# Re-timing of the fast attention path's software pipeline: shared PSUM bank assignment, spread of next-batch scores, and per-engine order of stack loads, projections, residual and second layernorm

A Trainium2 kernel in raw Bass, reviewed for correctness before it was run.

## The reference

~~~python
import numpy as np
import jax
import jax.numpy as jnp
def _softmax(x, axis=-1):
    return jax.nn.softmax(x, axis=axis)
def _gelu(x):
    return jax.nn.gelu(x, approximate=True)
def _silu(x):
    return jax.nn.silu(x)
def _sigmoid(x):
    return jax.nn.sigmoid(x)
def _layernorm(x, axis=-1, eps=1e-05):
    m = jnp.mean(x, axis=axis, keepdims=True)
    v = jnp.var(x, axis=axis, keepdims=True)
    return (x - m) / jnp.sqrt(v + eps)
def _scatter_add(tgt, idx, src, axis=0):
    return tgt.at[idx].add(src)
def _segment_sum(src, seg, n):
    return jax.ops.segment_sum(src, seg, n)
kernel_name = 'mk_xattn_ffn_d1_seqx_r4_313192'
def setup_inputs(seed: int=0):
    np.random.seed(seed)
    _w = jnp.asarray
    def _rec_inputs():
        import jax
        import jax.numpy as jnp
        _rk = jax.random.key(seed)
        x = -0.0002928 + 1 * jax.random.normal(jax.random.fold_in(_rk, 1), (8, 512, 256), jnp.float32)
        _lenS = 512 - jax.random.randint(jax.random.fold_in(_rk, 7), (8,), 0, max(1, 512 // 4) + 1, jnp.int32)
        _lenS2 = 1024 - jax.random.randint(jax.random.fold_in(_rk, 8), (8,), 0, max(1, 1024 // 4) + 1, jnp.int32)
        _ctx_1024P = jax.random.normal(jax.random.fold_in(_rk, 11), (8, 16, 256), jnp.float32)
        _ctx_1024c = jax.random.dirichlet(jax.random.fold_in(_rk, 511), 0.3 * jnp.ones((16,), jnp.float32), (8, 1024))
        _ctx_1024t = jnp.einsum('bsk,bkd->bsd', _ctx_1024c, _ctx_1024P)
        _ctx_1024t = _ctx_1024t * jax.lax.rsqrt(jnp.mean(jnp.square(_ctx_1024t)) + 1e-12) * 0.953939
        ctx_1024 = -1.39393e-06 + 0.999914 * (_ctx_1024t + 0.3 * jax.random.normal(jax.random.fold_in(_rk, 611), (8, 1024, 256), jnp.float32))
        _validS = jnp.arange(512)[None, :] < _lenS[:, None]
        _validS2 = jnp.arange(1024)[None, :] < _lenS2[:, None]
        _causal = jnp.tril(jnp.ones((512, 512), dtype=bool))
        mask_BxSxS2_bk1 = jnp.broadcast_to(_validS2[:, None, :], (8, 512, 1024))
        return (x, ctx_1024, mask_BxSxS2_bk1)
    x, ctx_1024, mask_BxSxS2_bk1 = _rec_inputs()
    def _L0_xattn_setup():
        import jax, jax.numpy as jnp
        import numpy as np
        B, TQ, TK, D, H = (2, 512, 512, 256, 16)
        key = jax.random.key(seed)
        ks = jax.random.split(key, 8)
        s = 1.0 / np.sqrt(D)
        x_q = jax.random.normal(ks[0], (B, TQ, D), jnp.float32)
        x_k = jax.random.normal(ks[1], (B, TK, D), jnp.float32)
        x_v = jax.random.normal(ks[2], (B, TK, D), jnp.float32)
        causal = jnp.triu(jnp.ones((TQ, TK), jnp.bool_), k=1)
        attn_mask = jnp.broadcast_to(causal, (B, TQ, TK))
        Wq = jax.random.normal(ks[3], (D, D), jnp.float32) * s
        Wk = jax.random.normal(ks[4], (D, D), jnp.float32) * s
        Wv = jax.random.normal(ks[5], (D, D), jnp.float32) * s
        Wo = jax.random.normal(ks[6], (D, D), jnp.float32) * s
        z = jnp.zeros((D,), jnp.float32)
        return {'x_q': x_q, 'x_k': x_k, 'x_v': x_v, 'attn_mask': attn_mask, 'Wq': Wq, 'bq': z, 'Wk': Wk, 'bk': z, 'Wv': Wv, 'bv': z, 'Wo': Wo, 'bo': z, 'n_heads': H}
    _L0_xattn_all = _L0_xattn_setup()
    _L0_xattn_in = {k: v for k, v in _L0_xattn_all.items() if k in ('Wq', 'bq', 'Wk', 'bk', 'Wv', 'bv', 'Wo', 'bo')}
    del _L0_xattn_all
    def _L0_ffn_setup():
        import jax, jax.numpy as jnp
        import numpy as np
        D = 256
        E = 12
        HS = 2 * D
        HR = 3 * D
        TAU = 1.5
        def _geglu(h):
            a, g = jnp.split(h, 2, axis=-1)
            return a * jax.nn.gelu(g, approximate=False)
        key = jax.random.key(seed)
        ks = jax.random.split(key, 12)
        def xavier(k, shape):
            fan_in, fan_out = (shape[-2], shape[-1])
            lim = jnp.sqrt(6.0 / (fan_in + fan_out))
            return jax.random.uniform(k, shape, jnp.float32, -lim, lim)
        x = jax.random.normal(ks[0], (2, 256, D), jnp.float32)
        Ws1 = xavier(ks[1], (D, 2 * HS))
        bs1 = jnp.zeros((2 * HS,), jnp.float32)
        Ws2 = xavier(ks[2], (HS, D))
        bs2 = jnp.zeros((D,), jnp.float32)
        We1 = xavier(ks[3], (E, D, 2 * HR))
        be1 = jnp.zeros((E, 2 * HR), jnp.float32)
        We2 = xavier(ks[4], (E, HR, D))
        be2 = jnp.zeros((E, D), jnp.float32)
        Wr = xavier(ks[5], (D, E))
        br = jnp.zeros((E,), jnp.float32)
        return {'x': x, 'Ws1': Ws1, 'bs1': bs1, 'Ws2': Ws2, 'bs2': bs2, 'We1': We1, 'be1': be1, 'We2': We2, 'be2': be2, 'Wr': Wr, 'br': br}
    _L0_ffn_all = _L0_ffn_setup()
    _L0_ffn_in = {k: v for k, v in _L0_ffn_all.items() if k in ('Ws1', 'bs1', 'Ws2', 'bs2', 'We1', 'be1', 'We2', 'be2', 'Wr', 'br')}
    del _L0_ffn_all
    return {'x': x, 'ctx_1024': ctx_1024, 'mask_BxSxS2_bk1': mask_BxSxS2_bk1, 'L0_xattn_Wq': _L0_xattn_in['Wq'], 'L0_xattn_bq': _L0_xattn_in['bq'], 'L0_xattn_Wk': _L0_xattn_in['Wk'], 'L0_xattn_bk': _L0_xattn_in['bk'], 'L0_xattn_Wv': _L0_xattn_in['Wv'], 'L0_xattn_bv': _L0_xattn_in['bv'], 'L0_xattn_Wo': _L0_xattn_in['Wo'], 'L0_xattn_bo': _L0_xattn_in['bo'], 'L0_ffn_Ws1': _L0_ffn_in['Ws1'], 'L0_ffn_bs1': _L0_ffn_in['bs1'], 'L0_ffn_Ws2': _L0_ffn_in['Ws2'], 'L0_ffn_bs2': _L0_ffn_in['bs2'], 'L0_ffn_We1': _L0_ffn_in['We1'], 'L0_ffn_be1': _L0_ffn_in['be1'], 'L0_ffn_We2': _L0_ffn_in['We2'], 'L0_ffn_be2': _L0_ffn_in['be2'], 'L0_ffn_Wr': _L0_ffn_in['Wr'], 'L0_ffn_br': _L0_ffn_in['br']}
def reference(x, ctx_1024, mask_BxSxS2_bk1, L0_xattn_Wq, L0_xattn_bq, L0_xattn_Wk, L0_xattn_bk, L0_xattn_Wv, L0_xattn_bv, L0_xattn_Wo, L0_xattn_bo, L0_ffn_Ws1, L0_ffn_bs1, L0_ffn_Ws2, L0_ffn_bs2, L0_ffn_We1, L0_ffn_be1, L0_ffn_We2, L0_ffn_be2, L0_ffn_Wr, L0_ffn_br):
    import jax
    import jax.numpy as jnp
    def _L0_xattn_ref(x_q, x_k, x_v, attn_mask, Wq, bq, Wk, bk, Wv, bv, Wo, bo, n_heads):
        import jax, jax.numpy as jnp
        import numpy as np
        B, TQ, TK, D, H = (2, 512, 512, 256, 16)
        Bv, Tq, Dm = x_q.shape
        Tk = x_k.shape[1]
        dh = Dm // n_heads
        Q = (jnp.einsum('btd,od->bto', x_q, Wq) + bq).reshape(Bv, Tq, n_heads, dh).transpose(0, 2, 1, 3)
        K = (jnp.einsum('btd,od->bto', x_k, Wk) + bk).reshape(Bv, Tk, n_heads, dh).transpose(0, 2, 1, 3)
        V = (jnp.einsum('btd,od->bto', x_v, Wv) + bv).reshape(Bv, Tk, n_heads, dh).transpose(0, 2, 1, 3)
        scale = 1.0 / np.sqrt(dh).astype(np.float32)
        scores = jnp.einsum('bhqd,bhkd->bhqk', Q, K) * scale
        scores = jnp.where(attn_mask[:, None, :, :], -jnp.inf, scores)
        A = jax.nn.softmax(scores, axis=-1)
        out = jnp.einsum('bhqk,bhkd->bhqd', A, V)
        out = out.transpose(0, 2, 1, 3).reshape(Bv, Tq, Dm)
        return jnp.einsum('btd,od->bto', out, Wo) + bo
    def _L0_ffn_ref(x, Ws1, bs1, Ws2, bs2, We1, be1, We2, be2, Wr, br):
        import jax, jax.numpy as jnp
        import numpy as np
        D = 256
        E = 12
        HS = 2 * D
        HR = 3 * D
        TAU = 1.5
        def _geglu(h):
            a, g = jnp.split(h, 2, axis=-1)
            return a * jax.nn.gelu(g, approximate=False)
        B, T, Dm = x.shape
        xf = x.reshape(-1, Dm)
        ys = _geglu(xf @ Ws1 + bs1) @ Ws2 + bs2
        logits = (xf @ Wr + br) / TAU
        top_val, top_idx = jax.lax.top_k(logits, 2)
        top_w = jax.nn.softmax(top_val, axis=-1)
        onehot = jax.nn.one_hot(top_idx, E, dtype=x.dtype)
        w = jnp.einsum('nke,nk->ne', onehot, top_w)
        h = jnp.einsum('nd,edh->enh', xf, We1) + be1[:, None, :]
        act = _geglu(h)
        yE = jnp.einsum('enh,ehd->end', act, We2) + be2[:, None, :]
        yr = jnp.einsum('end,ne->nd', yE, w)
        return (ys + yr).reshape(B, T, Dm)
    x = x + _L0_xattn_ref(_layernorm(x, axis=-1), ctx_1024, ctx_1024, mask_BxSxS2_bk1, L0_xattn_Wq, L0_xattn_bq, L0_xattn_Wk, L0_xattn_bk, L0_xattn_Wv, L0_xattn_bv, L0_xattn_Wo, L0_xattn_bo, 16)
    x = x + _L0_ffn_ref(_layernorm(x, axis=-1), L0_ffn_Ws1, L0_ffn_bs1, L0_ffn_Ws2, L0_ffn_bs2, L0_ffn_We1, L0_ffn_be1, L0_ffn_We2, L0_ffn_be2, L0_ffn_Wr, L0_ffn_br)
    return x
_drawn_inputs = setup_inputs
def setup_inputs(seed=0):
    import zlib
    import numpy as np
    out = dict(_drawn_inputs(seed))
    spreads = {'L0_xattn_bq': (0.0, 0.1),
     'L0_xattn_bk': (0.0, 0.1),
     'L0_xattn_bv': (0.0, 0.1),
     'L0_xattn_bo': (0.0, 0.1),
     'L0_ffn_bs1': (0.0, 0.1),
     'L0_ffn_bs2': (0.0, 0.1),
     'L0_ffn_be1': (0.0, 0.1),
     'L0_ffn_be2': (0.0, 0.1),
     'L0_ffn_br': (0.0, 0.1)}
    factors = {}
    for name, (base, spread) in spreads.items():
        noise = np.random.default_rng([zlib.crc32(name.encode()), seed]).standard_normal(out[name].shape)
        drawn = base * np.exp(spread * noise) if base else spread * noise
        out[name] = jnp.asarray(drawn.astype(out[name].dtype))
    for name, factor in factors.items():
        out[name] = (out[name] * factor).astype(out[name].dtype)
    return out
~~~

## The kernel before

This version passed the check below.

Parts that the change does not touch are left out, as marked.

~~~python
import concourse.bass as bass
from concourse import mybir
from contextlib import ExitStack
FP32, FP16, BF16 = mybir.dt.float32, mybir.dt.float16, mybir.dt.bfloat16
I32, U32, U8 = mybir.dt.int32, mybir.dt.uint32, mybir.dt.uint8
ALU, ACT, AX = mybir.AluOpType, mybir.ActivationFunctionType, mybir.AxisListType
P = 128
B, TQ, TK, D = 8, 512, 1024, 256
H, DH = 16, 16
LEFT = 2
QT = TQ // P
DT = D // P
N = B * TQ
NT = N // P
KC = 256
NPAIR = H // 2
PARTS = 4
GROUPS = H // 4
E, HS, HR = 12, 512, 768
TAU = 1.5
EPS = 1e-5
MASKED = -60000.0
MASK_ROWS = 14
NEG = -1e30
class Path:
    ONCE = ("cleared", "extras", "began")
    LEFT_OVER = ("scattered", "rows_out")
    ONLY_MASKED = ("mask_loaded", "mask_ready", "negm", "odd_last")
    def __init__(self, nc, ctx, name, chunks, buffers, masked, before=None):
        self.name, self.chunks, self.buffers, self.masked = name, chunks, buffers, masked
        c = len(chunks)
        self.nc_ = c
        self.per = dict(
            x_loaded=16, ctx_loaded=16 * c, res_loaded=16, mask_loaded=16, mask_ready=1,
            ln1_link=2, ve1=1, rstd1=1, xn_ready=1, xT_mm=2, xTh=2, xTl=2, q_mm=2, qf=2, qh=2, ql=2,
# ... lines 36 to 41 left out
            picks_ready=1, rank_mm=1, place_link=5, scattered=16 * 2 * QT, rows_out=1, words_loaded=32, summed=QT - 1, odd_link=2,
            odd_last=1, worst=1, began=1, cleared=1, extras=16 * 2 * (buffers + max(buffers, c)))
        if before is None:
            self.passed = ctx.enter_context(nc.semaphore(f"{name}_passed"))
            self.sem = {n: ctx.enter_context(nc.semaphore(f"{name}_{n}")) for n in self.per}
            self.ahead = dict(self.per, scattered=0)
        else:
            self.passed, self.sem = before.passed, before.sem
            self.ahead = {n: before.ahead[n] + before.per[n] * (0 if n in self.ONLY_MASKED else 1 if n in self.ONCE else
                                                                B - LEFT if n in self.LEFT_OVER else B)
                          for n in self.per}
    def start_ahead(self, eng):
        for n, s in self.sem.items():
            if self.ahead[n]:
                eng.sem_inc(s, self.ahead[n])
    def until(self, eng, name, count, alone=False):
        if isinstance(count, int) and count <= 0:
            return
        eng.wait_ge(self.sem[name], count + self.ahead[name])
        if alone and not isinstance(count, int):
            eng.sem_inc(self.passed, 1)
    def of(self, name, b, k):
        return b * self.per[name] + k
MISC = dict(oX3=1, cT=0, xT0=1, xT1=0, onT0=1, onT1=0, oX0=1, K=0, O0=1, O1=0, Q0=1, Q1=0,
            mT=1, oX1=0, x2T0=1, x2T1=0, oX2=1, V=0, R=1, rank=1, odd=0)
def attention(nc, path, io, keep, scratch):
    ctx = ExitStack()
    C, NB, general = path.nc_, path.buffers, path.masked
    sem, until, of, sem_per = path.sem, path.until, path.of, path.per
    def sb(name, shape, dt):
        return ctx.enter_context(nc.sbuf_tensor(f"{path.name}_{name}", shape, dt))
    xbuf = sb("xbuf", [P, QT, D], FP32)
    xres = sb("xres", [P, QT, D], FP32)
    xn = sb("xn", [P, QT, D], FP32)
    stats = sb("stats", [P, QT, 6], FP32)
    mv = sb("mv", [P, QT, 2], FP32)
    rstd = sb("rstd", [P, QT], FP32)
    xTh = sb("xTh", [P, DT, TQ], FP16)
    xTl = sb("xTl", [P, DT, TQ], FP16)
    qf = sb("qf", [P, DT, TQ], FP32)
    qh = sb("qh", [P, DT, TQ], FP16)
    ql = sb("ql", [P, DT, TQ], FP16)
    cbuf = sb("cbuf", [P, 2, D], FP32)
    cTh = sb("cTh", [P, DT, KC], FP16)
    cTl = sb("cTl", [P, DT, KC], FP16)
    kf = sb("kf", [P, DT, KC], FP32)
    kh = sb("kh", [P, DT, KC], FP16)
    kl = sb("kl", [P, DT, KC], FP16)
# ... lines 90 to 92 left out
    V = [sb(f"V{u}", [P, 2, H, 32], FP32) for u in range(nk)]
    NPT = 4 if general else 8
    PT = sb("PT", [P, NPT, TQ], FP32)
# ... lines 96 to 120 left out
    pos = sb("pos", [P, 2, QT], I32)
    if not general:
        WORDS, LASTW = TK // 4, KC // 4
        words = sb("words", [P, QT, WORDS], I32)
        sums = sb("sums", [P, WORDS], I32)
        shown = sb("shown", [P, LASTW], I32)
        shown4 = sb("shown4", [P, LASTW], I32)
        diff = sb("diff", [P, WORDS], I32)
        worst = sb("worst", [P, WORDS], I32)
        most = sb("most", [P, 1], FP32)
        odd_row = sb("odd_row", [P, 1], FP32)
    if general:
        mask8 = sb("mask8", [P, QT, TK], U8)
        maskb = sb("maskb", [P, QT, TK], BF16)
    psS = [ctx.enter_context(nc.psum_tensor(f"{path.name}_psS{i}", [P, 512], FP32)) for i in range(2)]
    psT = [ctx.enter_context(nc.psum_tensor(f"{path.name}_psT{i}", [P, 512], FP32)) for i in range(2)]
    psV = [ctx.enter_context(nc.psum_tensor(f"{path.name}_psV{i}", [P, 512], FP32)) for i in range(2)]
    psM = [ctx.enter_context(nc.psum_tensor(f"{path.name}_psM{i}", [P, 512], FP32)) for i in range(2)]
    qstk, kstk = scratch["qstk"], scratch["kstk"]
    x_v = io["x"].rearrange("b (t p) d -> b p t d", p=P)
    c_v = io["ctx"].rearrange("b (c t p) d -> b c p t d", p=P, t=2)
    m_v = io["mask"].rearrange("b (t p) k -> b p t k", p=P)
    UNITS = 2 * C * GROUPS
    SCORES = (0, 0, 6, 7, 7, 7, 5, 0)
    def kv(u, c):
        return c if general else u
    def batches(eng, body):
        if general:
            with eng.Fori(0, B) as b:
                body(b, 0)
            return
        body(0, 0)
        body(1, 1)
        with eng.Fori(0, (B - 4) // 2) as pair:
            body(pair * 2 + 2, 0)
            body(pair * 2 + 3, 1)
        body(B - 2, 0)
        body(B - 1, 1)
    def first(b):
        return isinstance(b, int) and b == 0
    def left_over(b):
        return not general and isinstance(b, int) and b >= B - LEFT
    def early(b):
        return isinstance(b, int) and b < 2
    def follows(b, n):
        return not isinstance(b, int) or b + n < B
    nc.disable_value_cache = general
    block = ctx.enter_context(nc.Block())
    @block.sync
    def _(sp):
# ... lines 171 to 182 left out
        def write_q(b):
            until_sp("qs_loaded", of("qs_loaded", b, 0))
            for part, (tile, done) in enumerate(((qh, "qh"), (ql, "ql"))):
                until_sp(done, of(done, b, DT))
                sp.dma_start(qstk[part].rearrange("(o p) q -> p o q", p=P), tile[:]).then_inc(sem["qstk_w"], 16)
        def stack_q(b, u):
            until_sp("qstk_w", of("qstk_w", b, 32))
            until_sp("st_mm", of("st_mm", b - NB + 1, 0))
# ... lines 191 to 197 left out
        def write_k(b, i):
            n = sem_per["kz_loaded"] // C
            until_sp("kz_loaded", of("kz_loaded", b, n * i))
            for part, (tile, done) in enumerate(((kh, "kh"), (kl, "kl"))):
                until_sp(done, of(done, b, i + 1))
                sp.dma_start(kstk[part].rearrange("(o p) k -> p o k", p=P), tile[:]).then_inc(sem["kstk_w"], 16)
        def stack_k(b, u, i):
            until_sp("kstk_w", of("kstk_w", b, 32 * (i + 1)))
            until_sp("st_mm", of("st_mm", b - NB + 1, 0))
# ... lines 207 to 216 left out
        def extra_rows():
            until_sp("cleared", 1)
            for j in range(2):
# ... lines 220 to 223 left out
                for tile in Kz:
                    sp.dma_start(tile[r:r + DH, :, j, :],
                                 scratch["k_rows"].unsqueeze(1).to_broadcast([DH, NPAIR, KC])).then_inc(sem["extras"], 16)
        def max_rows(b, u):
            until_sp("mT_ready", of("mT_ready", b, 1))
            until_sp("m_rows", of("m_rows", b, 0))
            sp.dma_start(scratch["max_rows"], mT16[:]).then_inc(sem["m_saved"], 16)
            until_sp("m_saved", of("m_saved", b, 16))
            for j in range(2):
                sp.dma_start(Qs[u][64 * j + 48:64 * j + 49, :, :],
                             scratch["max_rows"].rearrange("(o t j) q -> j o t q", j=2, o=1)[j])\
                    .then_inc(sem["m_rows"], 16)
        def save_xn2(b):
# ... lines 237 to 243 left out
        if general:
            extra_rows()
            until_sp("extras", sem_per["extras"])
            with sp.Fori(0, B) as b:
                until_sp("st_mm", of("st_mm", b, 0))
                sp.dma_start(mask8[:], m_v[b]).then_inc(sem["mask_loaded"], 16)
                load_x(b)
                for i in range(C):
                    load_ctx(b, i)
                    if i == 0:
                        load_res(b)
                        write_q(b)
                        stack_q(b, 0)
                    write_k(b, i)
                    stack_k(b, 0, i)
                max_rows(b, 0)
                save_xn2(b)
            until_sp("xn2_saved", of("xn2_saved", B, 0))
            return
        load_x(0)
        load_ctx(0, 0)
        extra_rows()
        load_x(1)
        load_ctx(1, 0)
        until_sp("extras", sem_per["extras"])
        for b in range(2):
            write_k(b, 0)
            write_q(b)
            if b == 0:
                stack_k(b, b, 0)
                stack_q(b, b)
        max_rows(0, 0)
        def slot(b, u):
            if follows(b, 2):
                load_x(b + 2)
                load_ctx(b + 2, 0)
            if follows(b, 1):
                stack_q(b + 1, 1 - u)
                stack_k(b + 1, 1 - u, 0)
            load_words(b)
            if follows(b, 2):
                write_k(b + 2, 0)
                write_q(b + 2)
            if not first(b):
                save_xn2(b - 1)
            load_res(b)
            if follows(b, 1):
                max_rows(b + 1, 1 - u)
        batches(sp, slot)
        save_xn2(B - 1)
        until_sp("xn2_saved", of("xn2_saved", B, 0))
    @block.tensor
    def _(pe):
        held = [None, None]
        ahead = dict(b=None, u=0, n=0, left=0)
        def start_scores(b, u, n, count):
            ahead.update(b=b, u=u, n=n, left=count)
        def one_score():
            if ahead["left"]:
                scores(ahead["b"], ahead["u"], ahead["n"])
                ahead.update(n=ahead["n"] + 1, left=ahead["left"] - 1)
        def misc(what, b, reader, k=1):
            bank = MISC[what]
            if held[bank]:
                until(pe, *held[bank])
            held[bank] = (reader, of(reader, b, k))
            return psM[bank]
        def transposes(what, b, src, done, reader):
            for dt in range(DT):
                ps = misc(f"{what}{dt}", b, reader, dt + 1)
                for t in range(QT):
# ... lines 315 to 328 left out
        def xT(b):
            until(pe, "xn_ready", of("xn_ready", b, 1))
            transposes("xT", b, xn, "xT_mm", "xTl")
        def cT(b, i):
            until(pe, "ctx_loaded", of("ctx_loaded", b, 16 * (i + 1)))
            ps = misc("cT", b, "cTl", i + 1)
            for dt in range(DT):
                for t in range(2):
                    mm = nc.tensor.transpose(ps[:, dt * KC + t * P:dt * KC + (t + 1) * P],
                                             cbuf[:, t, dt * P:(dt + 1) * P], keep["ident"][:])
            mm.then_inc(sem["cT_mm"], 1)
        def q_proj(b):
            until(pe, "xTl", of("xTl", b, 2))
            for o in range(DT):
# ... lines 343 to 370 left out
        def stacks_ready(b):
            until(pe, "qs_loaded", of("qs_loaded", b + 1, 0))
            until(pe, "kz_loaded", of("kz_loaded", b + 1, 0))
            if first(b) or general:
                until(pe, "extras", sem_per["extras"])
            if general:
                until(pe, "mask_ready", of("mask_ready", b, 1))
        def mT(b):
            if C == 1:
                until(pe, "max_done", of("max_done", b, 32))
            else:
                until(pe, "negm", of("negm", b, 1))
            ps = misc("mT", b, "mT_ready")
            for t in range(QT):
                mm = nc.tensor.transpose(ps[0:H, t * P:(t + 1) * P], negm[:, t, :], keep["ident"][:])
# ... lines 386 to 421 left out
        def o_proj(b):
            until(pe, "onTl", of("onTl", b, 2))
            for k in range(2):
# ... lines 425 to 430 left out
                mm.then_inc(sem["o_mm"], 1)
        def x2T(b):
            until(pe, "xn2_ready", of("xn2_ready", b, 1))
            transposes("x2T", b, xn2, "x2T_mm", "x2l")
        def router(b):
            until(pe, "x2l", of("x2l", b, 2))
# ... lines 437 to 441 left out
            mm.then_inc(sem["r_mm"], 1)
        def rank(b):
            until(pe, "picks_ready", of("picks_ready", b, 1))
            ps = misc("rank", b, "place_link", 2)
            for t in range(QT + 1):
                for s in range(min(t + 1, QT)):
# ... lines 448 to 453 left out
        if general:
            with pe.Fori(0, B) as b:
                held[:] = last_of(b - 1)
                xT(b)
                for i in range(C):
                    cT(b, i)
                    if i == 0:
                        q_proj(b)
                    k_proj(b, i)
                    v_proj(b, i)
                stacks_ready(b)
                for n in range(32 * C):
                    scores(b, 0, n)
                mT(b)
                for k in range(UNITS):
                    for i in range(4):
# ... lines 470 to 474 left out
                o_proj(b)
                x2T(b)
                router(b)
                rank(b)
            return
        for b in range(2):
            xT(b)
            cT(b, 0)
            k_proj(b, 0)
            q_proj(b)
            v_proj(b, 0)
        stacks_ready(0)
        for n in range(32):
            scores(0, 0, n)
        mT(0)
        for bank in held:
            until(pe, *bank)
        def slot(b, u):
            if not isinstance(b, int) or b == B - 2:
                held[:] = [("v_ready", of("v_ready", b + 1, 1)), ("rt_link", of("rt_link", b - 2, 1))]
            for i in range(4):
                scores_T(b, u, i)
            for k in range(UNITS):
                if k == 2 and follows(b, 1):
                    stacks_ready(b + 1)
                if follows(b, 1):
                    start_scores(b + 1, 1 - u, sum(SCORES[:k]), SCORES[k])
                for i in range(4):
                    if k + 1 < UNITS:
                        scores_T(b, u, 4 * (k + 1) + i)
                    one_score()
                weighted(b, u, k)
                one_score()
                if k == 0 and not early(b):
                    rank(b - 2)
                if k == 0 and not first(b):
                    oX(b - 1, 3)
                if k == 0 and follows(b, 2):
                    cT(b + 2, 0)
                if k == 1 and follows(b, 2):
                    xT(b + 2)
                if k == 2 and not first(b):
                    onT(b - 1)
                if k == 3:
                    oX(b, 0)
                if k == 3 and follows(b, 2):
                    k_proj(b + 2, 0)
                if k == 4 and not first(b):
                    o_proj(b - 1)
                if k == 5 and follows(b, 2):
                    q_proj(b + 2)
                while ahead["left"]:
                    one_score()
                if k == 6 and follows(b, 1):
                    mT(b + 1)
                if k == 6:
                    oX(b, 1)
                if k == 6 and not first(b):
                    x2T(b - 1)
            oX(b, 2)
            if follows(b, 2):
                v_proj(b + 2, 0)
            if not first(b):
                router(b - 1)
        batches(pe, slot)
        rank(B - 2)
        oX(B - 1, 3)
        onT(B - 1)
        o_proj(B - 1)
        x2T(B - 1)
        router(B - 1)
        until(pe, "odd_last", 2)
        nc.tensor.matmul(misc("odd", B - 1, "odd_last", 1)[0:1, 0:1], odd_row[:], keep["ones32"][:], start=True,
                         stop=True).then_inc(sem["odd_last"], 1)
        rank(B - 1)
    @block.scalar
    def _(act):
        def high(what, dst, b, after, done, n=DT):
            for dt in range(n):
                until(act, after, of(after, b, dt + 1))
                nc.scalar.activation(dst[:, dt, :], psM[MISC[f"{what}{dt}"]][:], ACT.Copy).then_inc(sem[done], 1)
        def xT_high(b):
            until(act, "q_mm", of("q_mm", b, 0))
            high("xT", xTh, b, "xT_mm", "xTh")
        def cT_high(b, i):
            until(act, "v_mm", of("v_mm", b, i))
            until(act, "cT_mm", of("cT_mm", b, i + 1))
            nc.scalar.activation(cTh[:].rearrange("p a k -> p (a k)"), psM[MISC["cT"]][:], ACT.Copy).then_inc(sem["cTh"], 1)
        def q_high(b):
            until(act, "qstk_w", of("qstk_w", b, 0))
# ... lines 565 to 572 left out
        def max_T(b):
            until(act, "m_rows", of("m_rows", b, 0))
            until(act, "mT_mm", of("mT_mm", b, 1))
            nc.scalar.activation(mT16[:], psM[MISC["mT"]][0:H, :], ACT.Copy).then_inc(sem["mT_ready"], 1)
        def exps(b, k, these=range(4)):
            for i in these:
                n = 4 * k + i
# ... lines 580 to 587 left out
        def onT_high(b):
            until(act, "o_mm", of("o_mm", b, 0))
            high("onT", onTh, b, "onT_mm", "onTh")
        def x2_high(b):
            until(act, "r_mm", of("r_mm", b, 0))
            high("x2T", x2h, b, "x2T_mm", "x2h")
        if general:
            with act.Fori(0, B) as b:
# ... lines 596 to 602 left out
                for k in range(UNITS):
                    exps(b, k)
                    if k % (2 * C) == 2 * C - 1:
                        out_T(b, k // (2 * C))
                onT_high(b)
                x2_high(b)
            return
        for b in range(2):
            xT_high(b)
            cT_high(b, 0)
            k_high(b, 0)
            q_high(b)
        max_T(0)
        def slot(b, u):
            for k in range(UNITS):
                exps(b, k, (0, 1))
                if k == 1 and follows(b, 2):
                    cT_high(b + 2, 0)
                if k == 2 and follows(b, 2):
                    xT_high(b + 2)
                if k == 3 and not first(b):
                    onT_high(b - 1)
                if k == 5 and follows(b, 2):
                    k_high(b + 2, 0)
                if k == 7 and follows(b, 2):
                    q_high(b + 2)
                if k == 7 and follows(b, 1):
                    max_T(b + 1)
                if k == 7 and not first(b):
                    x2_high(b - 1)
                exps(b, k, (2, 3))
                if k in (2, 4, 6):
                    out_T(b, (k - 2) // 2)
            out_T(b, 3)
        batches(act, slot)
        onT_high(B - 1)
        x2_high(B - 1)
    @block.vector
    def _(dve):
        ahead = dict(b=None, n=0, left=0)
        def one_maximum():
            if ahead["left"]:
                maximum(ahead["b"], ahead["n"])
                ahead.update(n=ahead["n"] + 1, left=ahead["left"] - 1)
        def low(what, dst, hi, b, after, done):
            for dt in range(DT):
                until(dve, after, of(after, b, dt + 1))
                nc.vector.tensor_tensor(dst[:, dt, :], psM[MISC[f"{what}{dt}"]][:], hi[:, dt, :],
                                        ALU.subtract).then_inc(sem[done], 1)
                one_maximum()
        def moments(b, src, st, mom, link):
            for t in range(QT):
                ins = nc.vector.bn_stats(st[:, t, :], src[:, t, :])
            ins.then_inc(sem[link], 1)
            until(dve, link, of(link, b, 1), alone=True)
            for t in range(QT):
                ins = nc.vector.bn_aggr(mom[:, t, :], st[:, t, :])
            ins.then_inc(sem[link], 1)
# ... lines 661 to 675 left out
        def cT_low(b, i):
            until(dve, "cTh", of("cTh", b, i + 1))
            nc.vector.tensor_tensor(cTl[:].rearrange("p a k -> p (a k)"), psM[MISC["cT"]][:],
                                    cTh[:].rearrange("p a k -> p (a k)"), ALU.subtract).then_inc(sem["cTl"], 1)
        def q_bias(b):
            for o in range(DT):
                until(dve, "ql", of("ql", b - 1, o + 1))
                until(dve, "q_mm", of("q_mm", b, o + 1))
                nc.vector.tensor_scalar(qf[:, o, :], psM[MISC[f"Q{o}"]][:], keep["bqk"][:, o:o + 1], DH ** -0.5,
                                        ALU.add, ALU.mult).then_inc(sem["qf"], 1)
        def k_bias(b, i):
            until(dve, "kl", of("kl", b, i))
            until(dve, "k_mm", of("k_mm", b, i + 1))
            for o in range(DT):
                ins = nc.vector.tensor_scalar(kf[:, o, :], psM[MISC["K"]][:, o * KC:(o + 1) * KC],
                                              keep["bqk"][:, 2 + o:3 + o], None, ALU.add)
            ins.then_inc(sem["kf"], 1)
        def v_bias(b, u, i):
            until(dve, "pv_mm", of("pv_mm", b - NB + 1, 0))
            until(dve, "v_mm", of("v_mm", b, i + 1))
            for t in range(2):
                ins = nc.vector.tensor_tensor(V[kv(u, i)][:, t, :, 0:DH],
                                              psM[MISC["V"]][:, t * D:(t + 1) * D].rearrange("p (h r) -> p h r", h=H),
                                              keep["bv"][:].rearrange("p (h r) -> p h r", h=H), ALU.add)
            ins.then_inc(sem["v_ready"], 1)
# ... lines 701 to 711 left out
        def row_max(b):
            if C > 1:
                until(dve, "max_done", of("max_done", b, 32 * C))
                nc.vector.tensor_reduce(negm[:].rearrange("p t h -> p (t h)"), mx[:].rearrange("p t h c -> p (t h) c"),
                                        AX.X, ALU.max, negate=True).then_inc(sem["negm"], 1)
        def normalised_out(b, g):
            k = MISC[f"oX{g}"]
            until(dve, "oX_mm", of("oX_mm", b, g + 1))
            src = psM[k][:].rearrange("p (t i r) -> p t i r", t=QT, i=4)
# ... lines 721 to 731 left out
        def residual(b):
            until(dve, "res_ready", of("res_ready", b, 1))
            for k in range(2):
                until(dve, "o_mm", of("o_mm", b, k + 1))
                dst = xres[:, 2 * k:2 * k + 2, :].rearrange("p t d -> p (t d)")
                nc.vector.tensor_tensor(dst, psM[MISC[f"O{k}"]][:], dst, ALU.add).then_inc(sem["x1_done"], 1)
        def ln2_moments(b):
            until(dve, "x1_done", of("x1_done", b, 2), alone=True)
# ... lines 740 to 747 left out
        def x2_low(b):
            until(dve, "r_mm", of("r_mm", b, 0))
            low("x2T", x2l, x2h, b, "x2h", "x2l")
        def route(b):
            until(dve, "r_mm", of("r_mm", b, 1))
            until(dve, "rt_link", of("rt_link", b, 0))
            nc.vector.tensor_tensor(lg[:], psM[MISC["R"]][:, 0:QT * E].rearrange("p (t e) -> p t e", t=QT),
                                    keep["br"][:].unsqueeze(1).to_broadcast([P, QT, E]), ALU.add).then_inc(sem["rt_link"], 1)
            until(dve, "rt_link", of("rt_link", b, 1), alone=True)
# ... lines 757 to 776 left out
        def places(b):
            until(dve, "rank_mm", of("rank_mm", b, 1))
            ranks = psM[MISC["rank"]]
            nc.vector.tensor_tensor(place[:], ranks[:, 0:QT * E].rearrange("p (t e) -> p t e", t=QT),
                                    keep["next_row"][:].unsqueeze(1).to_broadcast([P, QT, E]), ALU.add)\
# ... lines 782 to 813 left out
        if general:
            with dve.Fori(0, B) as b:
# ... lines 816 to 821 left out
                for i in range(C):
                    cT_low(b, i)
                    if i == 0:
                        q_bias(b)
                    k_bias(b, i)
                    v_bias(b, 0, i)
# ... lines 828 to 830 left out
                for g in range(GROUPS):
                    normalised_out(b, g)
                onT_low(b)
                residual(b)
# ... lines 835 to 840 left out
        for b in range(2):
            ln1_moments(b)
            ln1(b)
            xT_low(b)
            cT_low(b, 0)
            k_bias(b, 0)
            q_bias(b)
            v_bias(b, b, 0)
        for n in range(32):
            maximum(0, n)
        until(dve, "cleared", 1)
        def slot(b, u):
            if follows(b, 2):
                ln1_moments(b + 2)
                ln1(b + 2)
            for k in range(UNITS):
                if follows(b, 1):
                    ahead.update(b=b + 1, n=sum(SCORES[:k]), left=SCORES[k])
                for i in range(4):
                    one_maximum()
                between(b, k)
                while ahead["left"]:
                    one_maximum()
            if not first(b):
                x2_low(b - 1)
            normalised_out(b, 2)
            if follows(b, 2):
                v_bias(b + 2, u, 0)
            if not first(b):
                route(b - 1)
        def between(b, k):
            if k == 1:
                if not early(b):
                    places(b - 2)
                if not first(b):
                    normalised_out(b - 1, 3)
                if follows(b, 2):
                    cT_low(b + 2, 0)
            if k == 2 and follows(b, 2):
                xT_low(b + 2)
            if k == 3 and not first(b):
                onT_low(b - 1)
            if k == 4:
                normalised_out(b, 0)
                one_maximum()
                if follows(b, 2):
                    k_bias(b + 2, 0)
            if k == 5 and not first(b):
                residual(b - 1)
                one_maximum()
                ln2_moments(b - 1)
            if k == 6:
                if not first(b):
                    ln2(b - 1)
                if follows(b, 2):
                    q_bias(b + 2)
            if k == 7:
                normalised_out(b, 1)
                odd_keys(b)
        batches(dve, slot)
        places(B - 2)
        normalised_out(B - 1, 3)
        onT_low(B - 1)
        residual(B - 1)
        ln2_moments(B - 1)
        ln2(B - 1)
        x2_low(B - 1)
        nc.vector.tensor_reduce(most[:], worst[:], AX.X, ALU.max).then_inc(sem["odd_last"], 1)
        until(dve, "odd_last", 1)
        nc.vector.tensor_scalar(odd_row[:], most[:], 0.0, None, ALU.not_equal).then_inc(sem["odd_last"], 1)
        route(B - 1)
        until(dve, "odd_last", 3)
        nc.vector.tensor_copy(keep["odd_i"][:], psM[MISC["odd"]][0:1, 0:1])
        places(B - 1)
    @block.gpsimd
    def _(pool):
        def rstd_of(b, mom, link, rs, done, half):
            until(pool, link, of(link, b, 2))
            until(pool, done, of(done, b, 0), alone=True)
            nc.gpsimd.tensor_scalar(rs[:], mom[:, :, 1], EPS, None, ALU.add).then_inc(sem[half], 1)
            until(pool, half, of(half, b, 1))
            nc.gpsimd.tensor_tensor(rs[:], rs[:], keep["minus_half"][:], ALU.pow).then_inc(sem[done], 1)
        def q_low(b):
            until(pool, "qstk_w", of("qstk_w", b, 0))
            for o in range(DT):
# ... lines 926 to 972 left out
        if general:
            with pool.Fori(0, B) as b:
                rstd1(b)
                q_low(b)
                for i in range(C):
                    k_low(b, i)
                res_bias(b)
                rstd2_(b)
                keep_x1(b)
                scatter(b)
                rows_out(b)
            return
        for b in range(2):
            rstd1(b)
            k_low(b, 0)
            q_low(b)
        def slot(b, u):
            if follows(b, 2):
                rstd1(b + 2)
            if not early(b):
                scatter(b - 2)
            sum_words(b)
            if not first(b):
                res_bias(b - 1)
            if follows(b, 2):
                k_low(b + 2, 0)
            if not early(b):
                rows_out(b - 2)
            if not first(b):
                rstd2_(b - 1)
            if follows(b, 2):
                q_low(b + 2)
            if not first(b):
                keep_x1(b - 1)
        batches(pool, slot)
        res_bias(B - 1)
        rstd2_(B - 1)
        keep_x1(B - 1)
    nc.disable_value_cache = False
    ctx.close()
def setup(nc, ctx, io, keep, scratch, path_list):
    inner = ExitStack()
    def sb(name, shape, dt):
        return inner.enter_context(nc.sbuf_tensor(f"setup_{name}", shape, dt))
    def sem(name):
        return ctx.enter_context(nc.semaphore(f"setup_{name}"))
    names = ["Wq", "Wk", "Wv", "Wo"]
    raw = [sb(f"raw{w}", [P, DT, D], FP32) for w in names]
    raw_r = sb("rawWr", [P, DT, E], FP32)
    raw_b = sb("raw_b", [4, P], FP32)
    mask_row = sb("mask_row", [B, TK], U8)
    kmask = sb("kmask", [B, TK], FP16)
    rows = sb("rows", [DH, 1024], FP16)
    region_i = sb("region_i", [P, E], I32)
    psA = [inner.enter_context(nc.psum_tensor(f"setup_ps{i}", [P, 512], FP32)) for i in range(2)]
# ... lines 1028 to 1109 left out
def keep_tensors(nc, ctx):
    def sb(name, shape, dt):
        return ctx.enter_context(nc.sbuf_tensor(name, shape, dt))
# ... lines 1113 to 1136 left out
def scratch_tensors(nc):
    def dram(name, shape, dt):
        return nc.dram_tensor(name, shape, dt).ap()
    return dict(qstk=dram("qstk", [2, D, TQ], FP16), kstk=dram("kstk", [2, D, KC], FP16),
                xs=dram("expert_in", [X_ROWS, D], FP32), ys=dram("expert_out", [ROWS, D], FP32),
                max_rows=dram("max_rows", [H, TQ], FP16), kmask=dram("kmask_rows", [B, TK], FP16), q_rows=dram("q_rows", [DH, TQ], FP16),
                k_rows=dram("k_rows", [DH, KC], FP16), zero_row=dram("zero_row", [1, NPAIR, TQ], FP16))
NB = 256
NBT = NB // P
NBLK = (2 * N + E * (NB - 1)) // NB
ROWS = NBLK * NB
REGION = N + NB
X_ROWS = E * REGION + NB
FIRST_SHARED = 8
FEW = 4
SH_PAIRS, EX_PAIRS = HS // P, HR // P
class Stage:
    def __init__(self, nc, ctx, name, pairs):
        self.pairs = pairs
        self.per = dict(x_loaded=16, xT_mm=1, xh=1, xl=1, h_mm=pairs, gelu=pairs, act=pairs, acth=pairs,
                        actl=pairs, y_mm=1, y_ready=1, y_stored=16)
        self.ahead = dict(self.per)
        self.passed = ctx.enter_context(nc.semaphore(f"{name}_passed"))
        self.sem = {n: ctx.enter_context(nc.semaphore(f"{name}_{n}")) for n in self.per}
    start_ahead, until, of = Path.start_ahead, Path.until, Path.of
def feed_forward(nc, io, keep, scratch, shared, expert):
    ctx = ExitStack()
    def sb(name, shape, dt):
        return ctx.enter_context(nc.sbuf_tensor(f"ff_{name}", shape, dt))
    def semaphore(name):
        return ctx.enter_context(nc.semaphore(f"ff_{name}"))
# ... lines 1168 to 1172 left out
    cum = sb("cum", [P, E], FP32)
    first = sb("first", [P, E], FP32)
    first_i = sb("first_i", [P, E + 1], I32)
    ends_i = sb("ends_i", [P, E], I32)
# ... lines 1177 to 1210 left out
    RING = 4 * QT
    yg = sb("yg", [P, RING, 2, D], FP32)
    def bank(name):
        return ctx.enter_context(nc.psum_tensor(f"ff_{name}", [P, 512], FP32))
# ... lines 1215 to 1218 left out
    b_loaded, b_mm, b_ready = semaphore("b_loaded"), semaphore("b_mm"), semaphore("b_ready")
    link, cleared, zeroed = semaphore("link"), semaphore("cleared"), semaphore("zeroed")
    scattered, last_ready = semaphore("scattered"), semaphore("last_ready")
    table_ready, pos_ready, ratio_ready = semaphore("table_ready"), semaphore("pos_ready"), semaphore("ratio_ready")
    s_loaded, s_high, s_low = semaphore("s_loaded"), semaphore("s_high"), semaphore("s_low")
    w1_loaded, w2_loaded, b2_loaded = semaphore("w1_loaded"), semaphore("w2_loaded"), semaphore("b2_loaded")
    w_split = semaphore("w_split")
    alone = semaphore("alone")
    gathered = [semaphore(f"gathered{i}") for i in range(RING)]
    mixed, mix_link, stored = semaphore("mixed"), semaphore("mix_link"), semaphore("stored")
# ... lines 1229 to 1318 left out
    def _(pool):
# ... lines 1320 to 1336 left out
        PER = 2 * DT + 2
# ... lines 1338 to 1480 left out
    def _(dve):
# ... lines 1482 to 1501 left out
        nc.vector.tensor_scalar(beyond[:], blocks[:], float(-NB), float(REGION), ALU.mult, ALU.add)
        then(nc.vector.tensor_tensor(first[:], cum[:], blocks[:], ALU.subtract))
        nc.vector.tensor_copy(first_i[:, 0:E], first[:])
        then(nc.vector.tensor_tensor(past[:], past[:], beyond[:].unsqueeze(1).to_broadcast([P, NBLK + 1, E]), ALU.mult))
        then(nc.vector.tensor_reduce(start[:], past[:], AX.X, ALU.add))
        then(nc.vector.scalar_tensor_tensor(start[:], number[:], float(NB), start[:], ALU.mult, ALU.add))
        nc.vector.tensor_copy(start_i[:], start[:]).then_inc(table_ready, 1)
        then(nc.vector.scalar_tensor_tensor(shift[:], first[:], float(NB), keep["region"][:], ALU.mult, ALU.subtract))
        for k in range(2):
            ins = nc.vector.tensor_tensor(picked[:, k, :, :], keep["pick"][:, k, :, :],
# ... lines 1512 to 1588 left out
def xattn_moe(nc, io):
    ctx = ExitStack()
    with ctx:
# ... lines 1592 to 1596 left out
        attention(nc, fast, io, keep, scratch)
        odd = nc.values_load(keep["odd_i"][0:1, 0:1], min_val=0, max_val=P)
        with nc.If(odd > 0):
            attention(nc, whole, io, keep, scratch)
        feed_forward(nc, io, keep, scratch, shared, expert)
_INS = dict(x="x", ctx="ctx_1024", mask="mask_BxSxS2_bk1", Wq="L0_xattn_Wq", bq="L0_xattn_bq", Wk="L0_xattn_Wk",
# ... lines 1603 to 1605 left out
def kernel(**inputs):
# ... lines 1607 to 1612 left out
    for short, name in _INS.items():
        a = _np.ascontiguousarray(inputs[name])
        arrays[f"in_{name}_dram"] = a
        io[short] = nc.dram_tensor(f"in_{name}_dram", a.shape, _mybir.dt.from_np(a.dtype), kind="ExternalInput").ap()
    io["out"] = nc.dram_tensor("out_0_dram", (B, TQ, D), FP32, kind="ExternalOutput").ap()
# ... lines 1618 to 1621 left out
~~~

## The change

The change rebalances the two-buffer attention pipeline so that work for batches b-1, b+1 and b+2 fits better around the softmax units of batch b. Query and key stacks are now loaded one slot earlier, so next-batch scores can start at unit 1 and are spread more evenly over units 1 to 6. The query projection moves ahead of the output projection, and the second layernorm's transpose moves to the end of the slot. The `MISC` bank table and the orders on sync, PE, ScalarE, VectorE and GpSimd are adjusted to match.

~~~diff
--- before.py
+++ after.py
@@ -61,10 +61,10 @@
         if alone and not isinstance(count, int):
             eng.sem_inc(self.passed, 1)
     def of(self, name, b, k):
         return b * self.per[name] + k
-MISC = dict(oX3=1, cT=0, xT0=1, xT1=0, onT0=1, onT1=0, oX0=1, K=0, O0=1, O1=0, Q0=1, Q1=0,
-            mT=1, oX1=0, x2T0=1, x2T1=0, oX2=1, V=0, R=1, rank=1, odd=0)
+MISC = dict(oX3=1, cT=0, xT0=1, xT1=0, onT0=1, onT1=0, oX0=1, K=0, Q0=1, Q1=0, O0=1, O1=0,
+            mT=1, oX1=0, oX2=1, x2T0=0, x2T1=1, V=0, R=1, rank=1, odd=0)
 def attention(nc, path, io, keep, scratch):
     ctx = ExitStack()
     C, NB, general = path.nc_, path.buffers, path.masked
     sem, until, of, sem_per = path.sem, path.until, path.of, path.per
@@ -140,9 +140,9 @@
     x_v = io["x"].rearrange("b (t p) d -> b p t d", p=P)
     c_v = io["ctx"].rearrange("b (c t p) d -> b c p t d", p=P, t=2)
     m_v = io["mask"].rearrange("b (t p) k -> b p t k", p=P)
     UNITS = 2 * C * GROUPS
-    SCORES = (0, 0, 6, 7, 7, 7, 5, 0)
+    SCORES = (0, 4, 6, 6, 6, 6, 4, 0)
     def kv(u, c):
         return c if general else u
     def batches(eng, body):
         if general:
@@ -268,28 +268,27 @@
         until_sp("extras", sem_per["extras"])
         for b in range(2):
             write_k(b, 0)
             write_q(b)
-            if b == 0:
-                stack_k(b, b, 0)
-                stack_q(b, b)
+            stack_k(b, b, 0)
+            stack_q(b, b)
         max_rows(0, 0)
         def slot(b, u):
             if follows(b, 2):
                 load_x(b + 2)
                 load_ctx(b + 2, 0)
-            if follows(b, 1):
-                stack_q(b + 1, 1 - u)
-                stack_k(b + 1, 1 - u, 0)
             load_words(b)
             if follows(b, 2):
                 write_k(b + 2, 0)
                 write_q(b + 2)
+            if follows(b, 1):
+                max_rows(b + 1, 1 - u)
+            if follows(b, 2):
+                stack_k(b + 2, u, 0)
+                stack_q(b + 2, u)
             if not first(b):
                 save_xn2(b - 1)
             load_res(b)
-            if follows(b, 1):
-                max_rows(b + 1, 1 - u)
         batches(sp, slot)
         save_xn2(B - 1)
         until_sp("xn2_saved", of("xn2_saved", B, 0))
     @block.tensor
@@ -494,9 +493,9 @@
                 held[:] = [("v_ready", of("v_ready", b + 1, 1)), ("rt_link", of("rt_link", b - 2, 1))]
             for i in range(4):
                 scores_T(b, u, i)
             for k in range(UNITS):
-                if k == 2 and follows(b, 1):
+                if k == 1 and follows(b, 1):
                     stacks_ready(b + 1)
                 if follows(b, 1):
                     start_scores(b + 1, 1 - u, sum(SCORES[:k]), SCORES[k])
                 for i in range(4):
@@ -518,21 +517,21 @@
                 if k == 3:
                     oX(b, 0)
                 if k == 3 and follows(b, 2):
                     k_proj(b + 2, 0)
-                if k == 4 and not first(b):
+                if k == 4 and follows(b, 2):
+                    q_proj(b + 2)
+                if k == 5 and not first(b):
                     o_proj(b - 1)
-                if k == 5 and follows(b, 2):
-                    q_proj(b + 2)
                 while ahead["left"]:
                     one_score()
                 if k == 6 and follows(b, 1):
                     mT(b + 1)
                 if k == 6:
                     oX(b, 1)
-                if k == 6 and not first(b):
-                    x2T(b - 1)
             oX(b, 2)
+            if not first(b):
+                x2T(b - 1)
             if follows(b, 2):
                 v_proj(b + 2, 0)
             if not first(b):
                 router(b - 1)
@@ -623,18 +622,18 @@
                 if k == 3 and not first(b):
                     onT_high(b - 1)
                 if k == 5 and follows(b, 2):
                     k_high(b + 2, 0)
-                if k == 7 and follows(b, 2):
+                if k == 6 and follows(b, 2):
                     q_high(b + 2)
+                exps(b, k, (2, 3))
                 if k == 7 and follows(b, 1):
                     max_T(b + 1)
-                if k == 7 and not first(b):
-                    x2_high(b - 1)
-                exps(b, k, (2, 3))
                 if k in (2, 4, 6):
                     out_T(b, (k - 2) // 2)
             out_T(b, 3)
+            if not first(b):
+                x2_high(b - 1)
         batches(act, slot)
         onT_high(B - 1)
         x2_high(B - 1)
     @block.vector
@@ -860,11 +859,11 @@
                     one_maximum()
                 between(b, k)
                 while ahead["left"]:
                     one_maximum()
+            normalised_out(b, 2)
             if not first(b):
                 x2_low(b - 1)
-            normalised_out(b, 2)
             if follows(b, 2):
                 v_bias(b + 2, u, 0)
             if not first(b):
                 route(b - 1)
@@ -884,19 +883,17 @@
                 normalised_out(b, 0)
                 one_maximum()
                 if follows(b, 2):
                     k_bias(b + 2, 0)
-            if k == 5 and not first(b):
+            if k == 5 and follows(b, 2):
+                q_bias(b + 2)
+            if k == 6 and not first(b):
                 residual(b - 1)
-                one_maximum()
                 ln2_moments(b - 1)
-            if k == 6:
+            if k == 7:
+                normalised_out(b, 1)
                 if not first(b):
                     ln2(b - 1)
-                if follows(b, 2):
-                    q_bias(b + 2)
-            if k == 7:
-                normalised_out(b, 1)
                 odd_keys(b)
         batches(dve, slot)
         places(B - 2)
         normalised_out(B - 1, 3)
@@ -995,14 +992,14 @@
             if not first(b):
                 res_bias(b - 1)
             if follows(b, 2):
                 k_low(b + 2, 0)
+            if follows(b, 2):
+                q_low(b + 2)
             if not early(b):
                 rows_out(b - 2)
             if not first(b):
                 rstd2_(b - 1)
-            if follows(b, 2):
-                q_low(b + 2)
             if not first(b):
                 keep_x1(b - 1)
         batches(pool, slot)
         res_bias(B - 1)
~~~

## The check

The check is the build for the chip, then a run in the instruction-level simulator with its race detector on. The run must end, and the outputs must be finite and agree with the reference within bounds. The ways it can end:

A. it passes
B. a data race: two accesses to the same memory (SBUF, PSUM or DRAM) that nothing orders, a PSUM bank conflict among them
C. a semaphore race: a wait that different increments can meet, or an increment or clear that is not ordered with a wait and can change what the wait sees
D. deadlock or hang: instructions wait on each other for ever, whether the build finds the cycle, the simulator stops, or the run times out
E. NaN or inf turns up in an output or on the way
F. wrong values: finite, but they differ from the reference by more than the check allows
G. a read of memory that was never written or still holds another tile's data, or an access out of bounds
H. the build refuses the kernel: no space, an operand or instruction that the hardware rules do not allow, or a check of the builder such as low-precision accumulation
I. the chip stops the program with an error

## The review, before the run

The code synchronises by hand. The main risk is a cycle between in-order engine queues, followed by reuse of the two `psM` banks.

**Score count.** The new `SCORES = (0, 4, 6, 6, 6, 6, 4, 0)` sums to 32. `mT(b+1)` at unit 6 still finds `max_done` complete.

**Order of `psM` users.** PE now runs rank, oX3, cT, xT, onT, oX0, K, Q, O, mT, oX1, oX2, x2T, V, R. VectorE consumes them in the same order, and ScalarE reads its share in that order too. The slot still ends with V on bank 0 and R on bank 1. The reset `held[:] = [("v_ready", ...), ("rt_link", ...)]` therefore stays right after `x2T0` moves to bank 0.

**Stacks.**
- `stack_q(b + 2, u)` waits for `st_mm` of (b+1, 0), which means every `scores_T(b)` has finished with `Qs[u]` and `Kz[u]`.
- `write_q(b + 2)` waits for `qs_loaded` of (b+2, 0), so the single DRAM stack is not overwritten early. Increments of two batches cannot mix in one wait.
- In the prologue, `st_mm` for b=1 has count 0, so that wait is skipped correctly.
- `max_rows(b+1)` follows `mT_ready(b+1)`, which is after all of `scores(b+1)`.

**GpSimd.** `q_low(b+2)` needs `qf` (VectorE unit 5) and `qh` (ScalarE unit 6). Both precede `rstd2_(b-1)`, which `ln2(b-1)` needs at VectorE unit 7. No cycle is found here.

**Units 2 to 4.**
- PE issues five scores before its misc work and the sixth within it.
- At unit 2, VectorE takes four maxima, then `xT_low`, whose second subtraction comes before the sixth maximum.
- Unit 3 (`onT_low`) has the same shape.
- At unit 4, `normalised_out(b,0)`, the fifth maximum and `k_bias` all come before the sixth. These units are safe.

**Units 0 and 1, the place that deserves the least trust.** Take b=2, the first trip of the `Fori`.
- PE at unit 0 has `SCORES[0] = 0`, so it issues no score of batch 3.
- PE then runs `rank(b - 2)`. That call does `misc("rank", b, "place_link", 2)`, and `MISC` has `rank=1`, so `held[1]` becomes `place_link` of (0, 2).
- Next comes `oX(b - 1, 3)`, with `oX3=1`. The body of `oX` is not shown. It must wait for `places(0)` to finish reading bank 1, or the earlier version would already have raced.
- PE therefore stops inside unit 0 until VectorE runs `places(0)`.
- VectorE calls `places(b - 2)` from `between(b, 1)`. Ahead of it stands `for i in range(4): one_maximum()`.
- With the old `SCORES[1] = 0` those calls did nothing. With `SCORES[1] = 4` they are `maximum(3, 0)` to `maximum(3, 3)`.
- `maximum(3, 0)` needs `scores(3, 0)`. PE issues that only at unit 1, behind the `oX(1, 3)` on which it is stopped.

So PE waits for `place_link`, VectorE waits for a score, and each is behind the other in an in-order stream. The diff does not move `places` ahead of the maxima, and it does not move rank or oX3 behind the scores.

Slots 0 and 1 escape, because `early(b)` skips rank and places. In slot 1, `oX(0,3)` only needs the reader of `oX(0,2)`, which VectorE passed in slot 0. The hang thus appears after two clean slots. The Trainium skill's "Debugging Trainium Hangs" lists an unsatisfiable set of semaphore waits as a usual cause of such a stop.

**Other faults before that point.** No shape, dtype, allocation or arithmetic changes. The prologue and slots 0 and 1 keep reader-before-writer waits on every bank checked. The general path is built but is entered only for odd masks. Its `x2T` order still goes through `misc`.

Chances: A 3%, B 2%, C 1%, D 92%, E 0.5%, F 0.5%, G 0.5%, H 0.3%, I 0.2%.

Forecast: D.

## The result

The version deadlocked.

~~~text
DeadlockException: Deadlock detected!
simulate(): machine quiescent with 14 timeline(s) still parked — deadlock:
  core 0 I-15847: parked on DeviceAcquire { device: Engine { engine: PE, component: WAIT_STAGE }, role: OTHER, parts: DeviceParts { mask: 65535, mode: 0 } }
  core 0 I-1595: parked on DeviceAcquire { device: Engine { engine: PE, component: WAIT_STAGE }, role: OTHER, parts: DeviceParts { mask: 65535, mode: 0 } }
  core 0 I-1595: parked on SemWait { wait: SyncWait { sync_type: semaphore, id: 163, ant_name: Some("fast_place_link"), wait_mode: sem_ge_reg, wait_value: None, wait_reg: Some("PE_tmp_1592") }, receive_overhead_ns: 29 }
  core 0 I-1596: parked on DeviceAcquire { device: Engine { engine: PE, component: WAIT_STAGE }, role: OTHER, parts: DeviceParts { mask: 65535, mode: 0 } }
  core 0 I-1597: parked on DeviceAcquire { device: Engine { engine: PE, component: WAIT_STAGE }, role: OTHER, parts: DeviceParts { mask: 65535, mode: 0 } }
  core 0 I-1598: parked on DeviceAcquire { device: Engine { engine: PE, component: WAIT_STAGE }, role: OTHER, parts: DeviceParts { mask: 65535, mode: 0 } }
  core 0 I-3456: parked on SemWait { wait: SyncWait { sync_type: semaphore, id: 117, ant_name: Some("fast_cT_mm"), wait_mode: sem_ge_reg, wait_value: None, wait_reg: Some("Activation_tmp_3453") }, receive_overhead_ns: 8 }
  core 0 I-3458: parked on DeviceAcquire { device: Engine { engine: Activation, component: WAIT_STAGE }, role: OTHER, parts: DeviceParts { mask: 65535, mode: 0 } }
  core 0 I-4578: parked on SemWait { wait: SyncWait { sync_type: semaphore, id: 130, ant_name: Some("fast_s_mm"), wait_mode: sem_ge_reg, wait_value: None, wait_reg: Some("DVE_tmp_4575") }, receive_overhead_ns: 11 }
  core 0 I-478: parked on SemWait { wait: SyncWait { sync_type: semaphore, id: 122, ant_name: Some("fast_kh"), wait_mode: sem_ge_reg, wait_value: None, wait_reg: Some("SP_tmp_475") }, receive_overhead_ns: 0 }
  core 0 I-5750: parked on SemWait { wait: SyncWait { sync_type: semaphore, id: 163, ant_name: Some("fast_place_link"), wait_mode: sem_ge_reg, wait_value: None, wait_reg: Some("Pool_tmp_5747") }, receive_overhead_ns: 8 }
  Core 0: PE waits for DVE, DVE waits for PE.
  The program has branches, so an instruction said to be still to come may never run.
  Core 0: PE is stuck at I-1595 (Matmult, kernel.py:416): fast_place_link (Sem163) is 5 and must be >= 7. DVE I-4595 (TensorTensor, kernel.py:779) would add 1, but comes 9 instructions after I-4578, where DVE is stuck; 34 more instructions would add to it.
[cut]
~~~

## The repair

A later version passed the same check. Against the failing version:

~~~diff
--- before.py
+++ after.py
@@ -849,19 +849,19 @@
             maximum(0, n)
         until(dve, "cleared", 1)
         def slot(b, u):
             if follows(b, 2):
                 ln1_moments(b + 2)
                 ln1(b + 2)
             for k in range(UNITS):
                 if follows(b, 1):
                     ahead.update(b=b + 1, n=sum(SCORES[:k]), left=SCORES[k])
-                for i in range(4):
+                for i in range(4 if k > 1 else 0):
                     one_maximum()
                 between(b, k)
                 while ahead["left"]:
                     one_maximum()
             normalised_out(b, 2)
             if not first(b):
                 x2_low(b - 1)
             if follows(b, 2):
                 v_bias(b + 2, u, 0)
~~~

## Why

**What the wait says.** PE is stopped on `fast_place_link`, which is 5 and must be at least 7. `until` waits for `count + self.ahead[name]`. For the fast path `ahead` is `dict(self.per, scattered=0)`, so `place_link` starts 5 ahead. `misc("rank", b, "place_link", 2)` records `of("place_link", b, 2)`, which is 5b + 2. The wait value 5 + 5b + 2 = 7 gives b = 0. The call is `rank(b - 2)`, so the slot is b = 2. That is the first trip of the `Fori`, where `body(pair * 2 + 2, 0)` runs with `pair` 0. The value 5 is the head start alone: no link of `places(0)` has arrived.

**PE's order in that slot.**
1. At unit 0, `SCORES[0]` is 0, so no score of batch 3 is issued.
2. `rank(0)` takes bank 1 and leaves `held[1]` as `place_link` of (0, 2).
3. `oX(1, 3)` also uses bank 1 (`oX3=1`) and must wait for that reader.
4. Unit 1 and the first `one_score()` that issues a score of batch 3 come after it.

The stuck Matmult is at kernel.py:416. `kernel.py` numbering agrees with the changed file: the tool's line 779 is the first operation of `places`. Line 416 therefore falls in the left-out stretch between `mT` and `o_proj`, ahead of `router` and `rank`. That fits `oX` and rules out the matmuls of `rank` itself.

**VectorE's order.** Unit 0 has no maxima, and `between(b, 0)` does nothing. At unit 1, `for i in range(4): one_maximum()` comes before `between(b, k)`, and `places(b - 2)` is the first call there. With `SCORES[1]` raised from 0 to 4, those calls became `maximum(3, 0)` to `maximum(3, 3)`. They wait on `fast_s_mm`, where the tool shows a VectorE instruction parked. PE needs two adds, from 5 to 7; the instruction that the tool names for the next one, I-4595, comes 9 instructions later.

**The cycle.** PE waits at `oX(1, 3)` for `places(0)`. VectorE holds `places(0)` behind a maximum of batch 3. PE holds that batch's scores behind `oX(1, 3)`.

**The other parked engines follow from it.** ScalarE waits on `cT_mm`, since PE's `cT(b + 2, 0)` comes after `oX`. SP waits on `kh` for the next key stack, and GpSimd waits on `place_link`.

**The repair.** The one changed line is `for i in range(4 if k > 1 else 0):`.
- At unit 0 it changes nothing, because `left` is 0.
- At unit 1, `between(b, 1)` now runs first. `places(0)` frees bank 1, `oX(1, 3)` goes, and `normalised_out(1, 3)` and `cT_low(4, 0)` follow.
- `while ahead["left"]` then takes the four maxima.
- PE can issue `cT(4, 0)` before any score of batch 3, so nothing shown in `between(b, 1)` needs those scores.

This cures the cycle: no wait is dropped, and the total stays 32 maxima. The repaired version keeps the new `SCORES`, the `MISC` change, the earlier stack loads and the other moves, so none of them is a fault under this check. The `SCORES` entry of 4 was harmful only together with the old order of maxima and `between`.

**Not settled.** The bodies of `oX`, `maximum` and the rest of `places` are left out, so the 9 instructions cannot be itemised here. Going back to `SCORES[1] = 0`, with the four scores moved to later units so that the total stays 32, should also break this cycle. That is not run.

## On a chip

Yes: the cycle lies in the waits and instruction order of the code, so a chip would stop in the same slot and the execute would time out. This rests on the code and on the Trainium skill's "Debugging Trainium Hangs", which names unsatisfiable semaphore waits as a usual cause of a kernel-level hang; no chip run is shown.

## The review in hindsight

The review was right on both the cause and the letter. The deciding step was its remark on the loop before `between`: "With the old `SCORES[1] = 0` those calls did nothing. With `SCORES[1] = 4` they are `maximum(3, 0)` to `maximum(3, 3)`." It then set PE's order (rank, `oX(1, 3)`, then scores) against VectorE's (maxima, then `places(0)`).

It also picked the right trip. The 7 in the tool's message is the head start of 5 plus `of("place_link", 0, 2)`, which belongs to slot b = 2, as forecast.

The body of `oX` was not visible. The review bridged that by arguing that `oX` must wait for the reader of bank 1, since otherwise the earlier version would already have raced. The parked wait on `fast_place_link` bears this out. Its finding that units 2 to 4 are safe agrees with the repaired version, which leaves them as they were and passes.

## What to carry to other kernels

When a schedule table gives work to a step that used to have none, reread every loop that the zero had turned into a no-op, on each engine. Here four maxima became live ahead of the PSUM reader that the producer needed first. For each step, list both engines' instructions in order and check that no reader of a shared bank stands behind work the other engine issues only after reusing that bank. Trace a steady-state trip as well: the first slots can skip the calls that close the cycle, as `early(b)` did here.
